# A change to a kernel

A Trainium2 kernel in raw Bass for eight cores. Each change is traced through the code before it is run; then its result is given, and at the end why.

## The inputs

From the reference program:

~~~python
kernel_name = 'mk_prb_d1_jaxref_r4_8de6b6'
~~~

The reference program's inputs, by name, type and shape, before any split over the cores:

~~~text
L0_attn_x: float32 [8, 1024, 256]
L0_attn_Wqkv_w: float32 [768, 256]
L0_attn_Wqkv_b: float32 [768]
L0_attn_gn_w: float32 [256]
L0_attn_gn_b: float32 [256]
L0_attn_out_w: float32 [256, 256]
L0_attn_out_b: float32 [256]
L0_ffn_mix_kernel: float32 [3, 256]
L0_ffn_W1: float32 [9, 256, 64]
L0_ffn_b1: float32 [9, 64]
L0_ffn_W2: float32 [9, 64, 256]
L0_ffn_b2: float32 [9, 256]
L0_ffn_Wo1: float32 [256, 64]
L0_ffn_bo1: float32 [64]
L0_ffn_Wo2: float32 [64, 9]
L0_ffn_bo2: float32 [9]
L0_ffn_gamma: float32 [256]
L0_ffn_beta: float32 [256]
~~~

## The kernel

This version passes the check below. Parts that the changes do not touch are left out, as marked.

~~~python
from contextlib import ExitStack
import concourse.bass as bass
from concourse import mybir
ALU = mybir.AluOpType
ACT = mybir.ActivationFunctionType
F32 = mybir.dt.float32
F32R = mybir.dt.float32r
BF16 = mybir.dt.bfloat16
AX_X = mybir.AxisListType.X
EPS = 1e-5
P = 128
GROUP = 4
GROUPS = 2
PAIRS = 4
TILES = 2 * PAIRS
# ... lines 16 to 18 left out
DH = 8
SPLIT_ROWS = 65
WARM = 13
def columns(E, NJ, D, DC):
    def places(parts):
        at, found = 0, {}
# ... lines 25 to 33 left out
def block_kernel(nc, x, early, late, w1, w2, attn_w, out):
    S, D = x.shape
    DC = D // P
    NJ = w2.shape[1]
    DM = NJ * P // 10
    E = NJ * P // DM - 1
# ... lines 40 to 51 left out
    with ctx:
        def sb(name, shape, dt=F32):
            return ctx.enter_context(nc.sbuf_tensor(name, shape, dt))
        def sem(name):
            return ctx.enter_context(nc.semaphore(name))
# ... lines 57 to 64 left out
        w2_last = sb("w2_last", [P, D], F32R)
        attn_w_sb = sb("attn_w_sb", [P, DC, 5 * D])
        wqkvT, wq, outwT = attn_w_sb[:, :, 0:3 * D], attn_w_sb[:, :, 3 * D:4 * D], attn_w_sb[:, :, 4 * D:5 * D]
# ... lines 68 to 74 stand in the diff
        warm_out = sb("warm_out", [P, 1])
        def part(tile, at, name):
            first, width = at[name]
            return tile[:, first:first + width]
        ident, bq_col, gnw_col, gnb_col, tap, b1_col, bo1_col = [
            part(early_sb, early_at, n) for n in ("ident", "bq", "gnw", "gnb", "tap", "b1", "bo1")]
        path_of, feature_rank, rank, part_rows, bo2, wo2, b2, rows, head_mask, head_mean, beta, out_b, gamma = [
            part(late_sb, late_at, n) for n in (
# ... lines 83 to 100 stand in the diff
        router_h = sb("router_h", [P, GROUPS, GT])
        score = sb("score", [P, GROUP, E])
        best = sb("best", [P, GROUP])
# ... lines 104 to 110 left out
        z_stats = sb("z_stats", [P, TILES, 6])
        z_mv = sb("z_mv", [P, TILES, 2])
        z_var = sb("z_var", [P, TILES])
# ... lines 114 to 128 stand in the diff
        ctx_mean, ctx_bias = ctx_cols[:, :, 0], ctx_cols[:, :, 1]
        head_avg = sb("head_avg", [P, DC])
        dev = sb("dev", [P, DC])
# ... lines 132 to 141 left out
        bank = [ctx.enter_context(nc.psum_tensor(f"ps_bank{i}", [P, 512], F32)) for i in range(8)]
        ps_t = [bank[0], bank[1]]
        ps_ffn = [bank[p % 2] for p in range(PAIRS)]
# ... lines 145 to 151 stand in the diff
        ps_value = bank[3]
        ps_bias = bank[3]
        ps_mask = bank[7]
        ps_h = [bank[i] for i in (5, 6, 0, 1, 5, 6, 5, 6, 5, 6)]
        ps_warm = bank[6]
        def before(n):
            return max((m for m in range(n) if ps_h[m] is ps_h[n]), default=None)
# ... lines 159 to 165 stand in the diff
         path_bias_ready, prep_ready) = [sem(n) for n in (
             "var_ready", "rstd_ready", "x_shift_ready", "xn_even_ready", "xn_odd_ready", "t_ready", "xnT_ready",
             "center_ready", "xm_ready", "xm_hi_ready", "xm_lo_ready", "w1_hi_ready", "w1_lo_ready",
             "w2_hi_ready", "w2_lo_ready", "w2_last_ready", "b1_ready", "bias_done", "path_bias_ready", "prep_ready")]
        (h_ready, router_ready, scores_done, choice_ready, route_done, chosen_ready, masked, hm_hi_ready,
         hm_lo_ready) = [sem(n) for n in (
             "h_ready", "router_ready", "scores_done", "choice_ready", "route_done", "chosen_ready", "masked",
             "hm_hi_ready", "hm_lo_ready")]
        (ffn_ready, z_ready, z_var_ready, z_rstd_ready, attn_ready, x_biased, combined, attn_copied, out_ready,
         late_out_ready, xnT_hi_ready,
# ... lines 176 to 189 stand in the diff
        POOL_LAST = 2
        def chunk(c):
            return slice(P * c, P * (c + 1))
        def pair(p):
            return slice(2 * p, 2 * p + 2)
        def halves(ps, n=512):
            return ps[:, 0:n].rearrange("p (c n) -> p c n", c=DC)
# ... lines 197 to 201 left out
        def _(sp):
            sp.dma_start(x_sb[:, pair(0), :], x_dram[0]).then_inc(x_in[0], 16)
            sp.dma_start(early_sb[:, :], early).then_inc(early_in, 16)
            for p in range(1, PAIRS):
                sp.dma_start(x_sb[:, pair(p), :], x_dram[p]).then_inc(x_in[p], 16)
# ... lines 207 to 210 left out
            for p in (0, 2, 1):
# ... lines 212 to 215 left out
                sp.dma_start(out_dram[p], out_sb[:, pair(p), :]).then_inc(stored, 16)
            for t in range(2):
                sp.wait_ge(late_out_ready, PAIRS - 1 - POOL_LAST + t + 1)
                sp.dma_start(out_dram[PAIRS - 1][:, t, :], out_sb[:, TILES - 2 + t, :]).then_inc(stored, 16)
            sp.wait_ge(stored, 16 * (PAIRS + 1))
        @block.gpsimd
        def _(pool):
            def x_pow(p):
                pool.wait_ge(var_ready, p + 1)
                nc.gpsimd.tensor_tensor(x_rstd[:, pair(p)], x_var[:, pair(p)], minus_half[:, :].to_broadcast([P, 2]),
                                        ALU.pow).then_inc(rstd_ready, 1)
            def w1_low(i):
                pool.wait_ge(w1_hi_ready, i + 1)
                cols = W1_PARTS[i]
                nc.gpsimd.tensor_tensor(w1_lo[:, :, cols], w1_sb[:, :, cols], w1_hi[:, :, cols].bitcast(F32),
                                        ALU.subtract).then_inc(w1_lo_ready, 1)
            def mixed_low(g, c):
                pool.wait_ge(xm_hi_ready, DC * g + c + 1)
                nc.gpsimd.tensor_tensor(xm_lo[:, g, c, :], xm[:, g, c, :], xm_hi[:, g, c, :].bitcast(F32),
                                        ALU.subtract).then_inc(xm_lo_ready, 1)
            def normalise_odd(p):
# ... lines 237 to 243 stand in the diff
                r = DM if j == LAST else P
                pool.wait_ge(hm_hi_ready, m + 1)
                nc.gpsimd.tensor_tensor(hm_lo[g][0:r, j, :], hm[0:r, m % SLOTS, :], hm_hi[g][0:r, j, :].bitcast(F32),
                                        ALU.subtract).then_inc(hm_lo_ready, 1)
            def w2_low():
                pool.wait_ge(w2_hi_ready, 1)
                nc.gpsimd.tensor_tensor(w2_lo[:, :, :], w2_sb[:, 0:LAST, :], w2_hi[:, 0:LAST, :].bitcast(F32),
                                        ALU.subtract).then_inc(w2_lo_ready, 1)
            def head_pow():
                pool.wait_ge(head_var_ready, 1)
                nc.gpsimd.tensor_tensor(head_rstd[:, :], head_var[:, :], minus_half[:, :].to_broadcast([P, DC]),
                                        ALU.pow).then_inc(head_rstd_ready, 1)
            def bias_x(p):
                pool.wait_ge(attn_row_ready, 1)
                nc.gpsimd.tensor_tensor(x_sb[:, pair(p), :], x_sb[:, pair(p), :],
                                        attn_row[:, :].rearrange("p (o n) -> p o n", o=1).to_broadcast([P, 2, D]),
                                        ALU.add).then_inc(x_biased, 1)
            def z_pow(p):
                pool.wait_ge(z_var_ready, p + 1)
                nc.gpsimd.tensor_tensor(z_rstd[:, pair(p)], z_var[:, pair(p)], minus_half[:, :].to_broadcast([P, 2]),
                                        ALU.pow).then_inc(z_rstd_ready, 1)
            def add_attention(p):
                pool.wait_ge(combined, p + 1)
                pool.wait_ge(attn_copied, p + 1)
                nc.gpsimd.tensor_tensor(out_sb[:, pair(p), :], x_sb[:, pair(p), :], attn_sb[:, p, :, :],
                                        ALU.add).then_inc(out_ready, 1)
            pool.wait_ge(half_made, 1)
# ... lines 271 to 301 left out
        def _(act):
            def w1_high(i):
# ... lines 304 to 306 left out
                nc.scalar.activation(w1_hi[:, :, cols], w1_sb[:, :, cols], ACT.Copy).then_inc(w1_hi_ready, 1)
            def w2_high():
                act.wait_ge(w2_in, 16)
                nc.scalar.activation(w2_hi[:, 0:LAST, :], w2_sb[:, 0:LAST, :], ACT.Copy)
                nc.scalar.activation(w2_hi[0:DM, LAST, :], w2_sb[0:DM, LAST, :], ACT.Copy)
                nc.scalar.activation(w2_last[:, :], w2_sb[:, LAST, :], ACT.Copy).then_inc(w2_hi_ready, 1)
            def transposed(p):
# ... lines 314 to 320 stand in the diff
                    nc.scalar.activation(xm[:, g, c, :], xnT[:, c, 1 + GT * g:1 + GT * (g + 1)], ACT.Copy,
                                         scale=tap[:, 1, c:c + 1]).then_inc(center_ready, 1)
            def mixed_high(g, c):
                act.wait_ge(xm_ready, DC * g + c + 1)
                nc.scalar.activation(xm_hi[:, g, c, :], xm[:, g, c, :], ACT.Copy).then_inc(xm_hi_ready, 1)
# ... lines 326 to 329 left out
            def choices(g):
                act.wait_ge(route_done, g + 1)
                nc.scalar.activation(chosen[:, g, :], ps_mask[:, :], ACT.Copy).then_inc(chosen_ready, 1)
            def hidden_high(m):
# ... lines 334 to 336 left out
                if j == LAST:
                    nc.scalar.activation(hm_lo[g][DM:P, j, :], hm[0:DM, m % SLOTS, :], ACT.Copy)
                nc.scalar.activation(hm_hi[g][0:r, j, :], hm[0:r, m % SLOTS, :], ACT.Copy).then_inc(hm_hi_ready, 1)
            def attention_high(g):
                act.wait_ge(xnT_ready, DC * 2 * (g + 1))
                nc.scalar.activation(xnT_hi[:, :, GT * g:GT * (g + 1)], xnT[:, :, 1 + GT * g:1 + GT * (g + 1)],
                                     ACT.Copy).then_inc(xnT_hi_ready, 1)
# ... lines 344 to 353 stand in the diff
            def copy_attention(p):
                act.wait_ge(attn_ready, p + 1)
                nc.scalar.activation(attn_sb[:, p, :, :], halves(ps_attn[p]), ACT.Copy).then_inc(attn_copied, 1)
            act.wait_ge(half_made, 1)
# ... lines 358 to 367 left out
            mixed_high(0, 1)
            center(1)
            w1_high(2)
# ... lines 371 to 389 stand in the diff
            attention_high(1)
            hidden_high(6)
            hidden_high(7)
            hidden_high(8)
            hidden_high(9)
            read(ps_chain, attn_hi[:, :, :], map_out_done, attn_hi_ready)
# ... lines 396 to 398 left out
        def _(dve):
# ... lines 400 to 404 left out
            def link(ins):
                dve.wait_ge(dve_done, done(ins))
            def x_statistics(p):
                dve.wait_ge(x_in[p], 16)
                for t in (2 * p, 2 * p + 1):
                    last = nc.vector.bn_stats(x_stats[:, t, :], x_sb[:, t, :])
                return done(last)
            def x_variance(p, after):
                dve.wait_ge(dve_done, after)
                dve.nop(nofuse=True)
                for t in (2 * p, 2 * p + 1):
                    last = nc.vector.bn_aggr(x_mv[:, t, :], x_stats[:, t, :])
                link(last)
                nc.vector.tensor_scalar(x_var[:, pair(p)], x_mv[:, pair(p), 1], EPS, None, ALU.add)\
                    .then_inc(var_ready, 1)
            def x_offset(p):
                dve.wait_ge(rstd_ready, p + 1)
                nc.vector.scalar_tensor_tensor(x_shift[:, pair(p)], x_mv[:, pair(p), 0], -1.0, x_rstd[:, pair(p)],
                                               ALU.mult, ALU.mult).then_inc(x_shift_ready, 1)
            def normalise_even(p):
# ... lines 425 to 431 stand in the diff
                for c in range(DC):
                    dve.wait_ge(center_ready, DC * g + c + 1)
                    left.append(done(nc.vector.scalar_tensor_tensor(
                        xm[:, g, c, :], xnT[:, c, GT * g:GT * (g + 1)], tap[:, 0, c:c + 1], xm[:, g, c, :],
                        ALU.mult, ALU.add)))
                dve.wait_ge(xnT_ready, DC * min(2 * g + 3, PAIRS))
                for c in range(DC):
                    dve.wait_ge(dve_done, left[c])
                    nc.vector.scalar_tensor_tensor(xm[:, g, c, :], xnT[:, c, 2 + GT * g:2 + GT * (g + 1)],
                                                   tap[:, 2, c:c + 1], xm[:, g, c, :],
                                                   ALU.mult, ALU.add).then_inc(xm_ready, 1)
            def bias_blocks():
# ... lines 444 to 454 stand in the diff
                hi, lo = slice(DM, RK), slice(RL, RL + E)
                for r in (hi, lo):
                    last = nc.vector.tensor_tensor(path_bias[r, :], ps_bias[r, 0:D], b2[r, :], ALU.add)
                link(last)
                for r in (hi, lo):
                    last = nc.vector.tensor_copy(w2_hi[r, LAST, :], path_bias[r, :])
                link(last)
                nc.vector.tensor_tensor(w2_hi[lo, LAST, :], path_bias[lo, :], w2_hi[lo, LAST, :].bitcast(F32),
                                        ALU.subtract).then_inc(path_bias_ready, 1)
            def w2_last_low():
                dve.wait_ge(w2_hi_ready, 1)
                nc.vector.tensor_tensor(w2_last[DM:P, :], w2_sb[DM:P, LAST, :], w2_last[DM:P, :].bitcast(F32),
                                        ALU.subtract).then_inc(w2_last_ready, 1)
            def choose(g):
                dve.wait_ge(scores_done, g + 1)
                link(nc.vector.tensor_tensor(score[:, :, :], ps_mask[:, 0:GROUP * E].rearrange("p (t e) -> p t e", e=E),
                                             bo2.rearrange("p (o e) -> p o e", o=1).to_broadcast([P, GROUP, E]),
                                             ALU.add))
                link(nc.vector.tensor_reduce(best[:, :], score[:, :, :], AX_X, ALU.max))
# ... lines 474 to 476 left out
                link(nc.vector.tensor_tensor(tied[:, :, :], tied[:, :, :],
                                             rank.rearrange("p (o e) -> p o e", o=1).to_broadcast([P, GROUP, E]),
                                             ALU.mult))
                nc.vector.tensor_reduce(choice[:, g, :], tied[:, :, :], AX_X, ALU.max).then_inc(choice_ready, 1)
# ... lines 481 to 484 left out
            def mask(m):
# ... lines 486 to 491 left out
                nc.vector.scalar_tensor_tensor(hm[0:r, m % SLOTS, :], chosen[0:r, g, :], feature_rank[0:r, j:j + 1],
                                               ps_h[n][0:r, :], ALU.is_equal, ALU.mult).then_inc(masked, 1)
            def attention_low(g):
                dve.wait_ge(xnT_hi_ready, g + 1)
                nc.vector.tensor_tensor(xnT_lo[:, :, GT * g:GT * (g + 1)], xnT[:, :, 1 + GT * g:1 + GT * (g + 1)],
# ... lines 497 to 531 stand in the diff
                nc.vector.tensor_copy(ctx_cols[:, :, :], ps_small[:, DC:3 * DC].rearrange("p (c n) -> p c n", n=2))\
                    .then_inc(means_ready, 1)
# ... lines 534 to 541 stand in the diff
                dve.wait_ge(avg_done, 1)
                nc.vector.tensor_copy(head_avg[:, :], ps_small[:, 3 * DC:4 * DC])
                link(nc.vector.tensor_tensor(dev[:, :], ctx_mean, ps_small[:, 3 * DC:4 * DC], ALU.subtract))
                return done(nc.vector.tensor_tensor(dev[:, :], dev[:, :], dev[:, :], ALU.mult))
            def feature_spread(after):
                dve.wait_ge(dve_done, after)
                nc.vector.scalar_tensor_tensor(second[:, :], square_sum[:, :], 1.0 / S, dev[:, :], ALU.mult,
                                               ALU.add).then_inc(second_ready, 1)
            def head_variance():
                dve.wait_ge(var_done, 1)
                nc.vector.tensor_scalar(head_var[:, :], ps_small[:, 4 * DC:5 * DC], EPS, None, ALU.add)\
                    .then_inc(head_var_ready, 1)
            def group_norm():
                dve.wait_ge(head_rstd_ready, 1)
                nc.vector.tensor_tensor(gn_shift[:, :], ctx_bias, head_avg[:, :], ALU.subtract)
                link(nc.vector.tensor_tensor(gn_scale[:, :], head_rstd[:, :], gnw_col, ALU.mult))
                dve.nop(nofuse=True)
                for c in range(DC):
                    last = nc.vector.tensor_scalar(outw_scaled[:, c, :], outwT[:, c, :], gn_scale[:, c:c + 1],
                                                   None, ALU.mult)
                last.then_inc(scaled_ready, 1)
                link(nc.vector.tensor_tensor(gn_shift[:, :], gn_shift[:, :], gn_scale[:, :], ALU.mult))
                nc.vector.tensor_tensor(gn_shift[:, :], gn_shift[:, :], gnb_col, ALU.add).then_inc(shift_ready, 1)
            def matrix_low():
                dve.wait_ge(attn_hi_ready, 1)
                nc.vector.tensor_tensor(attn_lo[:, :, :], halves(ps_chain), attn_hi[:, :, :].bitcast(F32),
                                        ALU.subtract).then_inc(attn_lo_ready, 1)
            def attention_row():
                dve.wait_ge(row_done, 1)
                nc.vector.tensor_tensor(attn_row[:, :], ps_row[:, 0:D], row_bias[:, :], ALU.add)\
                    .then_inc(attn_row_ready, 1)
            def z_rows(p):
# ... lines 574 to 580 stand in the diff
                    last = nc.vector.bn_stats(z_stats[:, 2 * p + t, :], z[:, p % 2, t, :])
                return done(last)
            def z_moments(p, after):
                dve.wait_ge(dve_done, after)
                dve.nop(nofuse=True)
                for t in range(2):
                    last = nc.vector.bn_aggr(z_mv[:, 2 * p + t, :], z_stats[:, 2 * p + t, :])
                link(last)
                nc.vector.tensor_scalar(z_var[:, pair(p)], z_mv[:, pair(p), 1], EPS, None, ALU.add)\
                    .then_inc(z_var_ready, 1)
                for t in range(2):
                    last = nc.vector.scalar_tensor_tensor(z[:, p % 2, t, :], z[:, p % 2, t, :],
                                                          z_mv[:, 2 * p + t, 0:1], gamma, ALU.subtract, ALU.mult)
                return done(last)
            def combine(p, after):
# ... lines 596 to 598 left out
                dve.nop(nofuse=True)
                for t in range(2 * p, 2 * p + 2):
                    last = nc.vector.scalar_tensor_tensor(x_sb[:, t, :], z[:, p % 2, t % 2, :], z_rstd[:, t:t + 1],
                                                          x_sb[:, t, :], ALU.mult, ALU.add)
                last.then_inc(combined, 1)
            def final(p, parts):
# ... lines 605 to 607 left out
                for t in range(0, 2, n):
                    tiles = slice(2 * p + t, 2 * p + t + n)
                    nc.vector.tensor_tensor(out_sb[:, tiles, :], halves(ps_attn[p])[:, t:t + n, :], x_sb[:, tiles, :],
# ... lines 611 to 616 stand in the diff
            after = [x_statistics(0)]
            x_variance(0, after[0])
# ... lines 619 to 630 left out
            dve.wait_ge(early_in, 16)
            nc.vector.tensor_copy(ident_bf[:, :], ident)
# ... lines 633 to 655 stand in the diff
            feature_means()
            mask(5)
# ... lines 658 to 683 left out
        def _(pe):
            mm = nc.tensor.matmul
            def split_mm(ps, parts, started=False, ended=True):
                todo = [(a, r) for lh, ll, rh, rl in parts for a, r in ((lh, rh), (lh, rl), (ll, rh))]
                for i, (a, r) in enumerate(todo):
                    last = mm(ps, a, r, start=(i == 0 and not started), stop=(i == len(todo) - 1 and ended))
                return last
            def square(ps, lhs, rhs):
                for m in range(DC):
                    for c in range(DC):
                        last = mm(ps[:, D * m:D * (m + 1)], lhs(c, m), rhs(c), start=(c == 0), stop=(c == DC - 1))
                return last
            def transposes(p):
                pe.wait_ge(xn_even_ready, p + 1)
                pe.wait_ge(xn_odd_ready, p + 1)
                if p >= 2:
                    pe.wait_ge(xnT_ready, DC * (p - 1))
                for c in range(DC):
                    for t in range(2):
                        last = nc.tensor.transpose(ps_t[p % 2][:, PT * c + P * t:PT * c + P * (t + 1)],
                                                   xn[:, 2 * p + t, chunk(c)], ident)
                last.then_inc(t_ready, 1)
# ... lines 706 to 712 stand in the diff
                        last = mm(ps_bias[at:at + E, 0:D], b1_blocks[0:r, j, :], w2_sb[0:r, j, :],
# ... lines 714 to 722 stand in the diff
                    pe.wait_ge(masked, MASKS.index(before(n)) + 1)
                elif n >= 2:
                    pe.wait_ge(xnT_ready, DC * PAIRS)
                for c in range(DC):
                    pe.wait_ge(xm_hi_ready, DC * g + c + 1)
                    mm(ps_h[n][:, :], w1_hi[:, c, chunk(j)], xm_hi[:, g, c, :], start=(c == 0), stop=False)
                    pe.wait_ge(w1_lo_ready, w1_part(j))
                    mm(ps_h[n][:, :], w1_lo[:, c, chunk(j)], xm_hi[:, g, c, :], start=False, stop=False)
            def hidden_end(n):
                g, j = ORDER[n]
                for c in range(DC):
                    pe.wait_ge(xm_lo_ready, DC * g + c + 1)
                    last = mm(ps_h[n][:, :], w1_hi[:, c, chunk(j)], xm_lo[:, g, c, :], start=False,
                              stop=(c == DC - 1))
                last.then_inc(h_ready, 1)
            def hidden(n):
                hidden_begin(n)
                hidden_end(n)
# ... lines 741 to 756 left out
            def ffn(p, t):
# ... lines 758 to 767 left out
                ps, hi, lo = ps_ffn[p][:, D * t:D * (t + 1)], hm_hi[g], hm_lo[g]
                split_mm(ps, [(hi[:, j, toks], lo[:, j, toks], w2_hi[:, j, :], w2_lo[:, j, :])
                              for j in range(LAST)], ended=False)
                mm(ps, hi[:, LAST, toks], w2_hi[:, LAST, :], start=False, stop=False)
                last = mm(ps, lo[:, LAST, toks], w2_last[:, :], start=False, stop=True)
                if t == 1:
                    last.then_inc(ffn_ready, 1)
            def attention(p):
# ... lines 776 to 782 left out
                for t in range(2):
                    toks = slice(P * (2 * p + t), P * (2 * p + t + 1))
                    last = split_mm(ps_attn[p][:, D * t:D * (t + 1)],
# ... lines 786 to 848 stand in the diff
                    last = mm(ps_small[:, DC + 2 * c:DC + 2 * (c + 1)], kv[:, c, :], q_cols[:, c, :], start=True,
# ... lines 850 to 858 stand in the diff
            def head_spread():
                pe.wait_ge(second_ready, 1)
# ... lines 861 to 866 stand in the diff
                pe.wait_ge(shift_ready, 1)
                for c in range(DC):
                    last = mm(ps_row[:, 0:D], gn_shift[:, c:c + 1].to_broadcast([P, P]), outwT[:, c, :],
                              start=(c == 0), stop=(c == DC - 1))
                last.then_inc(row_done, 1)
            pe.wait_ge(warm_made, 1)
            for _i in range(WARM):
                mm(ps_warm[:, :], warm[:, 0:P], warm[:, :], start=True, stop=True)
            pe.wait_ge(early_in, 16)
            transposes(0)
            gram_tile(0)
            transposes(1)
            gram_tile(1)
            gram_tile(2)
# ... lines 881 to 910 stand in the diff
            hidden(6)
            head_spread()
            hidden(7)
            ffn(0, 0)
            ffn(0, 1)
            hidden(8)
            hidden(9)
# ... lines 918 to 921 left out
            for p in range(2, PAIRS):
                ffn(p, 0)
                ffn(p, 1)
            for p in range(PAIRS):
                attention(p)
def kernel(**inputs):
# ... lines 928 to 932 left out
    B, S, D = a["attn_x"].shape
    E, DM = a["ffn_b1"].shape
    NJ = (E + 1) * DM // P
    LAST = NJ - 1
    DC = D // P
# ... lines 938 to 958 left out
    part_rows = np.zeros((P, 1), f)
# ... lines 960 to 971 left out
    late = packed(late_places, {
        "path_of": path_of.reshape(NJ, P, E).transpose(1, 0, 2).reshape(P, NJ * E),
        "feature_rank": as_cols(feature_rank), "rank": np.tile(np.arange(E, 0, -1, dtype=f), (P, 1)),
        "part_rows": part_rows, "bo2": np.tile(a["ffn_bo2"], (P, 1)), "wo2": at_rows(E, [(DM, a["ffn_Wo2"])]),
        "b2": at_rows(D, [(DM, a["ffn_b2"]), (DM + 32, a["ffn_b2"])]),
        "rows": np.tile(a["attn_Wqkv_b"][D:], (P, 1)), "head_mask": same_head, "head_mean": same_head / DH,
# ... lines 978 to 997 left out
~~~

## The check

Each version is built for the chip and then run in the instruction-level simulator with its race detector on. The run must end, and the outputs must be finite and agree with the reference within bounds. A version can fail by a data race, a semaphore race, a deadlock, NaN or inf, wrong values, a read of memory that it has not written, or a refusal by the build. The simulator fills memory that was never written with NaN and refuses most reads of bytes that still belong to an earlier tile.

## Change 1, to the kernel above

~~~diff
--- before.py
+++ after.py
@@ -68,7 +68,6 @@
         b1_blocks = sb("b1_blocks", [P, NJ, E])
         path_bias = sb("path_bias", [P, D])
         ident_bf = sb("ident_bf", [P, P], BF16)
-        bk_parts = sb("bk_parts", [SPLIT_ROWS, D], F32R)
         row_bias = sb("row_bias", [P, D])
         minus_half = sb("minus_half", [P, 1])
         warm = sb("warm", [P, 512], BF16)
@@ -83,18 +82,17 @@
                 "path_of", "feature_rank", "rank", "part_rows", "bo2", "wo2", "b2", "rows", "head_mask",
                 "head_mean", "beta", "out_b", "gamma")]
         tap = tap.rearrange("p (j c) -> p j c", c=DC)
-        bk_row, bv_row = rows[0:SPLIT_ROWS, 0:D], rows[0:SPLIT_ROWS, D:2 * D]
+        bk_rows, bv_rows = rows[:, 0:D], rows[:, D:2 * D]
         x_sb = sb("x_sb", [P, TILES, D])
         x_stats = sb("x_stats", [P, TILES, 6])
         x_mv = sb("x_mv", [P, TILES, 2])
         x_var = sb("x_var", [P, TILES])
         x_rstd = sb("x_rstd", [P, TILES])
         x_shift = sb("x_shift", [P, TILES])
-        xn = sb("xn", [P, TILES, D])
+        xn = sb("xn", [P, TILES, D + 1])
         xnT = sb("xnT", [P, DC, S + 2])
         xnT_hi = sb("xnT_hi", [P, DC, S], F32R)
         xnT_lo = sb("xnT_lo", [P, DC, S], F32R)
-        col_sum = sb("col_sum", [P, DC, PAIRS])
         xm = sb("xm", [P, GROUPS, DC, GT])
         xm_hi = sb("xm_hi", [P, GROUPS, DC, GT], F32R)
         xm_lo = sb("xm_lo", [P, GROUPS, DC, GT], F32R)
@@ -114,15 +112,19 @@
         z_rstd = sb("z_rstd", [P, TILES])
         out_sb = x_sb
         tok_sum = sb("tok_sum", [P, DC])
-        sum_rows = sb("sum_rows", [SPLIT_ROWS, 2, D], F32R)
-        v_row = sb("v_row", [SPLIT_ROWS, D])
-        v_parts = sb("v_parts", [SPLIT_ROWS, D], F32R)
+        minus_mean = sb("minus_mean", [P, DC])
+        sum_rows = sb("sum_rows", [P, D])
+        mean_value = sb("mean_value", [P, D])
         gram = sb("gram", [P, DC, D])
-        gram_v = sb("gram_v", [P, DC, D])
+        gram_qv = sb("gram_qv", [P, DC, 2 * DC, P + 1])
+        bk_picked = sb("bk_picked", [P, DC, P])
+        bk_col = sb("bk_col", [P, DC])
+        key_sum = sb("key_sum", [P, DC])
+        kv_full = sb("kv_full", [P, DC, P])
         kv = sb("kv", [P, DC, P])
+        query_gram = sb("query_gram", [P, DC, P + 1])
         mapT = sb("mapT", [P, DC, D])
-        map_ = sb("map_", [P, DC, D])
-        quad = sb("quad", [P, DC, D])
+        quad = sb("quad", [P, DC, P])
         square_sum = sb("square_sum", [P, DC])
         q_cols = sb("q_cols", [P, DC, 2])
         ctx_cols = sb("ctx_cols", [P, DC, 2])
@@ -145,7 +147,10 @@
         ps_gram = bank[2]
         ps_turned = bank[4]
         ps_row = bank[2]
-        ps_map = bank[2]
+        ps_gram_qv = [bank[4], bank[2]]
+        ps_kv = bank[3]
+        ps_query = bank[4]
+        ps_quad = bank[2]
         ps_small = bank[3]
         ps_attn = [bank[2 + p % 2] for p in range(PAIRS)]
         ps_chain = bank[4]
@@ -159,7 +164,7 @@
         x_in = [sem(f"x_in{p}") for p in range(PAIRS)]
         early_in, late_in, w1_in, w2_in, attn_w_in = [
             sem(n) for n in ("early_in", "late_in", "w1_in", "w2_in", "attn_w_in")]
-        warm_made, half_made = sem("warm_made"), sem("half_made")
+        warm_made, half_made, ones_made = sem("warm_made"), sem("half_made"), sem("ones_made")
         dve_done = sem("dve_done")
         (var_ready, rstd_ready, x_shift_ready, xn_even_ready, xn_odd_ready, t_ready, xnT_ready, center_ready, xm_ready,
          xm_hi_ready, xm_lo_ready, w1_hi_ready, w1_lo_ready, w2_hi_ready, w2_lo_ready, w2_last_ready, b1_ready, bias_done,
@@ -176,14 +181,14 @@
          xnT_lo_ready) = [sem(n) for n in (
              "ffn_ready", "z_ready", "z_var_ready", "z_rstd_ready", "attn_ready", "x_biased", "combined", "attn_copied",
              "out_ready", "late_out_ready", "xnT_hi_ready", "xnT_lo_ready")]
-        (tok_sum_ready, sum_row_done, sum_parts_ready, v_row_done, v_parts_ready, gram_done,
-         gram_ready, gram_upper_ready, gram_turned, gram_v_done, gram_v_ready, kv_done, kv_ready, mapT_done, mapT_ready, map_done,
-         map_ready, q_sum_done, q_cols_ready, means_done, means_ready, quad_done, second_ready, avg_done, var_done, head_var_ready,
+        (gram_done, tok_sum_ready, spread_done, sum_rows_ready, value_done, value_ready, bk_ready,
+         gram_ready, gram_upper_ready, gram_turned, gram_qv_done, gram_qv_ready, kv_done, query_done, query_ready, kv_ready,
+         mapT_done, mapT_ready, q_cols_ready, means_done, means_ready, quad_done, second_ready, avg_done, var_done, head_var_ready,
          head_rstd_ready, shift_ready, scaled_ready, map_out_done, attn_hi_ready, attn_lo_ready, row_done,
          attn_row_ready) = [sem(n) for n in (
-             "tok_sum_ready", "sum_row_done", "sum_parts_ready", "v_row_done", "v_parts_ready", "gram_done",
-             "gram_ready", "gram_upper_ready", "gram_turned", "gram_v_done", "gram_v_ready", "kv_done", "kv_ready",
-             "mapT_done", "mapT_ready", "map_done", "map_ready", "q_sum_done", "q_cols_ready", "means_done", "means_ready", "quad_done",
+             "gram_done", "tok_sum_ready", "spread_done", "sum_rows_ready", "value_done", "value_ready", "bk_ready",
+             "gram_ready", "gram_upper_ready", "gram_turned", "gram_qv_done", "gram_qv_ready", "kv_done", "query_done",
+             "query_ready", "kv_ready", "mapT_done", "mapT_ready", "q_cols_ready", "means_done", "means_ready", "quad_done",
              "second_ready", "avg_done", "var_done", "head_var_ready", "head_rstd_ready", "shift_ready",
              "scaled_ready", "map_out_done", "attn_hi_ready", "attn_lo_ready", "row_done", "attn_row_ready")]
         stored = sem("stored")
@@ -237,7 +242,7 @@
                 pool.wait_ge(x_shift_ready, p + 1)
                 pool.nop(nofuse=True)
                 t = 2 * p + 1
-                nc.gpsimd.tensor_scalar(xn[:, t, :], x_sb[:, t, :], x_rstd[:, t:t + 1], x_shift[:, t:t + 1],
+                nc.gpsimd.tensor_scalar(xn[:, t, 0:D], x_sb[:, t, :], x_rstd[:, t:t + 1], x_shift[:, t:t + 1],
                                         ALU.mult, ALU.add).then_inc(xn_odd_ready, 1)
             def hidden_low(m):
                 g, j = ORDER[MASKS[m]]
@@ -314,7 +319,7 @@
                 act.wait_ge(t_ready, p + 1)
                 for c in range(DC):
                     nc.scalar.activation(xnT[:, c, 1 + PT * p:1 + PT * (p + 1)], ps_t[p % 2][:, PT * c:PT * (c + 1)],
-                                         ACT.Copy, accum_out=col_sum[:, c, p:p + 1]).then_inc(xnT_ready, 1)
+                                         ACT.Copy).then_inc(xnT_ready, 1)
             def center(g):
                 act.wait_ge(xnT_ready, DC * 2 * (g + 1))
                 for c in range(DC):
@@ -344,10 +349,20 @@
             def read(ps, dst, done, ready):
                 act.wait_ge(done, 1)
                 nc.scalar.activation(dst, halves(ps), ACT.Copy).then_inc(ready, 1)
-            def gram_upper():
-                act.wait_ge(gram_done, 1)
-                nc.scalar.activation(gram[:, 0, :], ps_gram[:, 0:D], ACT.Copy).then_inc(gram_upper_ready, 1)
-                nc.scalar.activation(gram[:, 1, P:D], ps_gram[:, D + P:2 * D], ACT.Copy)
+            def token_rows():
+                act.wait_ge(spread_done, 1)
+                nc.scalar.activation(sum_rows[:, :], ps_chain[:, 0:D], ACT.Copy).then_inc(sum_rows_ready, 1)
+            def gram_queries_values():
+                for m in range(DC):
+                    act.wait_ge(gram_qv_done, m + 1)
+                    nc.scalar.activation(gram_qv[:, m, :, 0:P],
+                                         ps_gram_qv[m][:, :].rearrange("p (a n) -> p a n", n=P),
+                                         ACT.Copy).then_inc(gram_qv_ready, 1)
+            def query_products():
+                act.wait_ge(query_done, 1)
+                nc.scalar.activation(query_gram[:, :, :],
+                                     ps_query[:, 0:DC * (P + 1)].rearrange("p (c n) -> p c n", n=P + 1),
+                                     ACT.Copy).then_inc(query_ready, 1)
             def gram_lower():
                 act.wait_ge(gram_turned, 1)
                 nc.scalar.activation(gram[:, 1, 0:P], ps_turned[:, 0:P], ACT.Copy).then_inc(gram_ready, 1)
@@ -371,19 +386,19 @@
             router(0)
             mixed_high(1, 0)
             mixed_high(1, 1)
-            gram_upper()
+            token_rows()
             choices(0)
             gram_lower()
             hidden_high(0)
             router(1)
-            read(ps_chain, gram_v[:, :, :], gram_v_done, gram_v_ready)
+            gram_queries_values()
             hidden_high(1)
             hidden_high(2)
+            query_products()
             w2_high()
             choices(1)
-            read(ps_map, map_[:, :, :], map_done, map_ready)
+            read(ps_chain, mapT[:, :, :], mapT_done, mapT_ready)
             hidden_high(3)
-            read(ps_chain, mapT[:, :, :], mapT_done, mapT_ready)
             attention_high(0)
             hidden_high(4)
             hidden_high(5)
@@ -425,7 +440,7 @@
                 dve.wait_ge(x_shift_ready, p + 1)
                 dve.nop(nofuse=True)
                 t = 2 * p
-                nc.vector.tensor_scalar(xn[:, t, :], x_sb[:, t, :], x_rstd[:, t:t + 1], x_shift[:, t:t + 1],
+                nc.vector.tensor_scalar(xn[:, t, 0:D], x_sb[:, t, :], x_rstd[:, t:t + 1], x_shift[:, t:t + 1],
                                         ALU.mult, ALU.add).then_inc(xn_even_ready, 1)
             def mix(g):
                 left = []
@@ -444,11 +459,12 @@
                 nc.vector.tensor_tensor(b1_blocks[:, :, :], path_of.rearrange("p (j e) -> p j e", e=E),
                                         b1_col.rearrange("p (j a) -> p j a", a=1).to_broadcast([P, NJ, E]),
                                         ALU.mult).then_inc(b1_ready, 1)
-            def constants():
-                link(nc.vector.tensor_scalar(bk_parts[:, :], bk_row, part_rows[0:SPLIT_ROWS, :], float(S),
-                                             ALU.mult, ALU.mult))
-                nc.vector.scalar_tensor_tensor(bk_parts[64:65, :], bk_row[64:65, :], float(S),
-                                               bk_parts[64:65, :].bitcast(F32), ALU.mult, ALU.subtract)
+            def key_bias():
+                for c in range(DC):
+                    last = nc.vector.scalar_tensor_tensor(bk_picked[:, c, :], bk_rows[:, chunk(c)], 1.0, ident, ALU.mult,
+                                                          ALU.mult, accum_out=bk_col[:, c:c + 1])
+                last.then_inc(bk_ready, 1)
+            def row_biases():
                 nc.vector.tensor_tensor(row_bias[:, :], beta, out_b, ALU.add).then_inc(prep_ready, 1)
             def path_biases():
                 dve.wait_ge(bias_done, 1)
@@ -497,35 +513,42 @@
                                         xnT_hi[:, :, GT * g:GT * (g + 1)].bitcast(F32),
                                         ALU.subtract).then_inc(xnT_lo_ready, 1)
             def token_sum():
-                dve.wait_ge(xnT_ready, DC * PAIRS)
-                nc.vector.tensor_reduce(tok_sum[:, :], col_sum[:, :, :], AX_X, ALU.add).then_inc(tok_sum_ready, 1)
-            def sum_parts():
-                dve.wait_ge(sum_row_done, 1)
-                s_row = ps_chain[:, 0:D]
-                nc.vector.tensor_scalar(sum_rows[:, 0, :], s_row[0:SPLIT_ROWS, :], part_rows[0:SPLIT_ROWS, :], None,
-                                        ALU.mult)
-                link(nc.vector.tensor_scalar(sum_rows[:, 1, :], s_row[0:SPLIT_ROWS, :], -1.0 / S, None, ALU.mult))
-                nc.vector.tensor_tensor(sum_rows[64:65, 0, :], s_row[64:65, :], sum_rows[64:65, 0, :].bitcast(F32),
-                                        ALU.subtract)
-                nc.vector.scalar_tensor_tensor(sum_rows[32:33, 1, :], s_row[32:33, :], -1.0 / S,
-                                               sum_rows[32:33, 1, :].bitcast(F32), ALU.mult,
-                                               ALU.subtract).then_inc(sum_parts_ready, 1)
-            def mean_value():
-                dve.wait_ge(v_row_done, 1)
-                link(nc.vector.scalar_tensor_tensor(v_row[:, :], ps_value[0:SPLIT_ROWS, 0:D], 1.0 / S, bv_row,
-                                                    ALU.mult, ALU.add))
-                link(nc.vector.tensor_copy(v_parts[:, :], v_row[:, :]))
-                nc.vector.tensor_tensor(v_parts[32:33, :], v_row[32:33, :], v_parts[32:33, :].bitcast(F32),
-                                        ALU.subtract).then_inc(v_parts_ready, 1)
+                dve.wait_ge(gram_done, 1)
+                sums = ps_gram[:, D:D + P + 2:P + 1]
+                nc.vector.tensor_scalar(minus_mean[:, :], sums, -1.0 / S, None, ALU.mult)
+                nc.vector.tensor_copy(tok_sum[:, :], sums).then_inc(tok_sum_ready, 1)
+                for c in range(DC):
+                    nc.vector.tensor_copy(gram_qv[:, c, :, P], ps_gram[:, D + (P + 1) * c:D + (P + 1) * c + 1]
+                                          .to_broadcast([P, 2 * DC]))
+            def centre_gram():
+                dve.wait_ge(sum_rows_ready, 1)
+                dve.nop(nofuse=True)
+                nc.vector.scalar_tensor_tensor(gram[:, 0, :], sum_rows[:, :], minus_mean[:, 0:1], ps_gram[:, 0:D],
+                                               ALU.mult, ALU.add).then_inc(gram_upper_ready, 1)
+                nc.vector.scalar_tensor_tensor(gram[:, 1, P:D], sum_rows[:, P:D], minus_mean[:, 1:2],
+                                               ps_gram[:, D + 1:D + 1 + P], ALU.mult, ALU.add).then_inc(gram_upper_ready, 1)
+            def value_mean():
+                dve.wait_ge(value_done, 1)
+                nc.vector.scalar_tensor_tensor(mean_value[:, :], ps_value[:, 0:D], 1.0 / S, bv_rows, ALU.mult,
+                                               ALU.add).then_inc(value_ready, 1)
             def head_blocks():
                 dve.wait_ge(kv_done, 1)
-                nc.vector.tensor_tensor(kv[:, :, :], halves(ps_chain, DC * P),
+                dve.wait_ge(bk_ready, 1)
+                link(nc.vector.scalar_tensor_tensor(key_sum[:, :], bk_col[:, :], float(S), ps_kv[:, P:2 * (P + 1):P + 1],
+                                                    ALU.mult, ALU.add))
+                dve.wait_ge(value_ready, 1)
+                dve.nop(nofuse=True)
+                for c in range(DC):
+                    last = nc.vector.scalar_tensor_tensor(kv_full[:, c, :], mean_value[:, chunk(c)], key_sum[:, c:c + 1],
+                                                          ps_kv[:, (P + 1) * c:(P + 1) * c + P], ALU.mult, ALU.add)
+                link(last)
+                nc.vector.tensor_tensor(kv[:, :, :], kv_full[:, :, :],
                                         head_mask.rearrange("p (o n) -> p o n", o=1).to_broadcast([P, DC, P]),
                                         ALU.mult).then_inc(kv_ready, 1)
             def query_columns():
-                dve.wait_ge(q_sum_done, 1)
+                dve.wait_ge(query_ready, 1)
                 nc.vector.tensor_copy(q_cols[:, :, 1], bq_col)
-                nc.vector.scalar_tensor_tensor(q_cols[:, :, 0], ps_small[:, 0:DC], 1.0 / S, bq_col, ALU.mult,
+                nc.vector.scalar_tensor_tensor(q_cols[:, :, 0], query_gram[:, :, P], 1.0 / S, bq_col, ALU.mult,
                                                ALU.add).then_inc(q_cols_ready, 1)
             def feature_means():
                 dve.wait_ge(means_done, 1)
@@ -534,8 +557,8 @@
             def quadratic():
                 dve.wait_ge(quad_done, 1)
                 for c in range(DC):
-                    last = nc.vector.scalar_tensor_tensor(quad[:, c, :], ps_chain[:, D * c:D * (c + 1)], 1.0,
-                                                          mapT[:, c, :], ALU.mult, ALU.mult,
+                    last = nc.vector.scalar_tensor_tensor(quad[:, c, :], ps_quad[:, chunk(c)], 1.0,
+                                                          kv[:, c, :], ALU.mult, ALU.mult,
                                                           accum_out=square_sum[:, c:c + 1])
                 return done(last)
             def deviations():
@@ -574,7 +597,7 @@
                 dve.wait_ge(ffn_ready, p + 1)
                 if p >= 2:
                     dve.wait_ge(combined, p - 1)
-                nc.vector.tensor_tensor(z[:, p % 2, :, :], halves(ps_ffn[p]), xn[:, pair(p), :],
+                nc.vector.tensor_tensor(z[:, p % 2, :, :], halves(ps_ffn[p]), xn[:, pair(p), 0:D],
                                         ALU.add).then_inc(z_ready, 1)
                 dve.wait_ge(z_ready, p + 1)
                 for t in range(2):
@@ -611,6 +634,7 @@
                                             ALU.add).then_inc(late_out_ready, 1)
             nc.vector.memset(warm[:, :], 0.0).then_inc(warm_made, 1)
             nc.vector.memset(minus_half[:, :], -0.5).then_inc(half_made, 1)
+            nc.vector.memset(xn[:, :, D:D + 1], 1.0).then_inc(ones_made, 1)
             for at in (0, S + 1):
                 nc.vector.memset(xnT[:, :, at:at + 1], 0.0)
             nc.vector.memset(w2_hi[DM:P, LAST, :].bitcast(F32), 0.0)
@@ -633,23 +657,24 @@
             x_offset(3)
             normalise_even(3)
             mix(0)
+            mix(1)
             token_sum()
             dve.wait_ge(late_in, 16)
             bias_blocks()
-            constants()
-            sum_parts()
-            mix(1)
+            key_bias()
+            centre_gram()
+            value_mean()
             choose(0)
-            mean_value()
             path_rows(0)
             mask(0)
             mask(1)
             path_biases()
             mask(2)
+            row_biases()
             choose(1)
+            query_columns()
             head_blocks()
             mask(3)
-            query_columns()
             w2_last_low()
             path_rows(1)
             mask(4)
@@ -706,7 +731,7 @@
             def bias_products():
                 pe.wait_ge(b1_ready, 1)
                 pe.wait_ge(w2_in, 16)
-                pe.wait_ge(v_parts_ready, 1)
+                pe.wait_ge(value_ready, 1)
                 for j in range(NJ):
                     r = DM if j == LAST else P
                     for at in (DM, RL):
@@ -714,9 +739,16 @@
                                   start=(j == 0), stop=(j == LAST), skip_group_check=True)
                 last.then_inc(bias_done, 1)
             def gram_tile(t):
-                for c in range(DC):
-                    mm(ps_gram[:, D * c + P * c:D * (c + 1)], xn[:, t, chunk(c)], xn[:, t, P * c:D],
-                       start=(t == 0 and c == 0), stop=False, skip_group_check=True)
+                if t == 0:
+                    pe.wait_ge(ones_made, 1)
+                at = 0
+                for c in range(DC):
+                    n = D + 1 - P * c
+                    last = mm(ps_gram[:, at:at + n], xn[:, t, chunk(c)], xn[:, t, P * c:D + 1],
+                              start=(t == 0 and c == 0), stop=(t == TILES - 1 and c == DC - 1), skip_group_check=True)
+                    at += n
+                if t == TILES - 1:
+                    last.then_inc(gram_done, 1)
             def hidden_begin(n):
                 g, j = ORDER[n]
                 if before(n) is not None:
@@ -786,63 +818,49 @@
                                     [(xnT_hi[:, c, toks], xnT_lo[:, c, toks], attn_hi[:, c, :], attn_lo[:, c, :])
                                      for c in range(DC)])
                 last.then_inc(attn_ready, 1)
-            def sum_row():
+            def token_spread():
                 pe.wait_ge(tok_sum_ready, 1)
                 for c in range(DC):
-                    last = nc.tensor.transpose(ps_chain[0:SPLIT_ROWS, chunk(c)],
-                                               tok_sum[:, c:c + 1].to_broadcast([P, SPLIT_ROWS]), ident)
-                last.then_inc(sum_row_done, 1)
+                    last = nc.tensor.transpose(ps_chain[:, chunk(c)], tok_sum[:, c:c + 1].to_broadcast([P, P]), ident)
+                last.then_inc(spread_done, 1)
             def value_row():
                 pe.wait_ge(attn_w_in, 16)
                 for c in range(DC):
-                    last = mm(ps_value[0:SPLIT_ROWS, 0:D], tok_sum[:, c:c + 1].to_broadcast([P, SPLIT_ROWS]),
+                    last = mm(ps_value[:, 0:D], tok_sum[:, c:c + 1].to_broadcast([P, P]),
                               wqkvT[:, c, 2 * D:3 * D], start=(c == 0), stop=(c == DC - 1))
-                last.then_inc(v_row_done, 1)
-            def centre_gram():
-                pe.wait_ge(sum_parts_ready, 1)
-                for c in range(DC):
-                    last = mm(ps_gram[:, D * c + P * c:D * (c + 1)], sum_rows[:, 0, chunk(c)], sum_rows[:, 1, P * c:D],
-                              start=False, stop=(c == DC - 1), skip_group_check=True)
-                last.then_inc(gram_done, 1)
+                last.then_inc(value_done, 1)
             def gram_transpose():
                 pe.wait_ge(gram_upper_ready, 1)
                 nc.tensor.transpose(ps_turned[:, 0:P], gram[:, 0, P:D], ident).then_inc(gram_turned, 1)
-            def gram_values():
+            def gram_queries_values():
                 pe.wait_ge(gram_ready, 1)
-                pe.wait_ge(v_parts_ready, 1)
+                pe.wait_ge(gram_upper_ready, 2)
                 for m in range(DC):
                     for c in range(DC):
-                        mm(ps_chain[:, D * m:D * (m + 1)], gram[:, c, chunk(m)], wqkvT[:, c, 2 * D:3 * D],
-                           start=(c == 0), stop=False)
-                    last = mm(ps_chain[:, D * m:D * (m + 1)], sum_rows[:, 0, chunk(m)], v_parts[:, :], start=False,
-                              stop=True)
-                last.then_inc(gram_v_done, 1)
+                        last = mm(ps_gram_qv[m][:, :], gram[:, c, chunk(m)],
+                                  wqkvT.rearrange("p c (a n) -> p c a n", n=D)[:, c, 0:3:2, :],
+                                  start=(c == 0), stop=(c == DC - 1))
+                    last.then_inc(gram_qv_done, 1)
             def keys_values():
-                pe.wait_ge(gram_v_ready, 1)
-                pe.wait_ge(prep_ready, 1)
-                for m in range(DC):
-                    for c in range(DC):
-                        mm(ps_chain[:, chunk(m)], wqkvT[:, c, D + P * m:D + P * (m + 1)], gram_v[:, c, chunk(m)],
-                           start=(c == 0), stop=False)
-                    last = mm(ps_chain[:, chunk(m)], bk_parts[:, chunk(m)], v_parts[:, chunk(m)], start=False, stop=True)
-                last.then_inc(kv_done, 1)
-            def maps():
-                pe.wait_ge(kv_ready, 1)
-                for m in range(DC):
-                    for c in range(DC):
-                        last = mm(ps_map[:, D * m + P * c:D * m + P * (c + 1)], wq[:, c, chunk(m)], kv[:, c, :],
-                                  start=True, stop=True)
-                last.then_inc(map_done, 1)
-                for c in range(DC):
-                    last = mm(ps_chain[:, D * c:D * (c + 1)], kv[:, c, :], wq[:, c, :], start=True, stop=True)
-                last.then_inc(mapT_done, 1)
-            def query_sums():
+                pe.wait_ge(gram_qv_ready, DC)
                 pe.wait_ge(path_bias_ready, 1)
                 for m in range(DC):
                     for c in range(DC):
-                        last = mm(ps_small[:, m:m + 1], wqkvT[:, c, chunk(m)], tok_sum[:, c:c + 1], start=(c == 0),
-                                  stop=(c == DC - 1))
-                last.then_inc(q_sum_done, 1)
+                        last = mm(ps_kv[:, (P + 1) * m:(P + 1) * (m + 1)], wqkvT[:, c, D + P * m:D + P * (m + 1)],
+                                  gram_qv[:, c, DC + m, :], start=(c == 0), stop=(c == DC - 1))
+                last.then_inc(kv_done, 1)
+                for m in range(DC):
+                    for c in range(DC):
+                        last = mm(ps_query[:, (P + 1) * m:(P + 1) * (m + 1)], wqkvT[:, c, chunk(m)],
+                                  gram_qv[:, c, m, :], start=(c == 0), stop=(c == DC - 1))
+                last.then_inc(query_done, 1)
+            def maps():
+                pe.wait_ge(kv_ready, 1)
+                pe.wait_ge(q_cols_ready, 1)
+                pe.wait_ge(query_ready, 1)
+                for c in range(DC):
+                    last = mm(ps_chain[:, D * c:D * (c + 1)], kv[:, c, :], wq[:, c, :], start=True, stop=True)
+                last.then_inc(mapT_done, 1)
             def means():
                 pe.wait_ge(q_cols_ready, 1)
                 for c in range(DC):
@@ -850,9 +868,9 @@
                               stop=True)
                 last.then_inc(means_done, 1)
             def quadratic_form():
-                pe.wait_ge(map_ready, 1)
-                pe.wait_ge(mapT_ready, 1)
-                square(ps_chain, lambda c, m: map_[:, c, chunk(m)], lambda c: gram[:, c, :]).then_inc(quad_done, 1)
+                for c in range(DC):
+                    last = mm(ps_quad[:, chunk(c)], query_gram[:, c, 0:P], kv[:, c, :], start=True, stop=True)
+                last.then_inc(quad_done, 1)
             def head_average():
                 pe.wait_ge(means_ready, 1)
                 mm(ps_small[:, 3 * DC:4 * DC], head_mean, ctx_mean, start=True, stop=True).then_inc(avg_done, 1)
@@ -861,6 +879,7 @@
                 mm(ps_small[:, 4 * DC:5 * DC], head_mean, second[:, :], start=True, stop=True).then_inc(var_done, 1)
             def output_map():
                 pe.wait_ge(scaled_ready, 1)
+                pe.wait_ge(mapT_ready, 1)
                 square(ps_chain, lambda c, m: mapT[:, c, chunk(m)], lambda c: outw_scaled[:, c, :])\
                     .then_inc(map_out_done, 1)
             def output_row():
@@ -881,30 +900,27 @@
             transposes(2)
             gram_tile(3)
             transposes(3)
-            for t in range(4, 7):
+            for t in range(4, 8):
                 gram_tile(t)
-            sum_row()
             hidden_begin(0)
-            gram_tile(7)
             hidden_begin(1)
+            token_spread()
             hidden_end(0)
             hidden_end(1)
             value_row()
             scores(0)
-            centre_gram()
             hidden(2)
             route(0)
             gram_transpose()
             hidden(3)
             bias_products()
-            gram_values()
+            gram_queries_values()
             scores(1)
             hidden(4)
             keys_values()
-            query_sums()
             route(1)
+            hidden(5)
             maps()
-            hidden(5)
             means()
             quadratic_form()
             head_average()
~~~

### Trace

1. Hunks in order, with D=256, DC=2, P=128.
 - Buffers: `bk_parts`, `col_sum`, `v_row`, `v_parts`, `gram_v` and `map_` go. `xn` gets a 257th column. `gram_qv`, `bk_picked`, `key_sum`, `kv_full`, `query_gram`, `minus_mean` and `mean_value` arrive.
 - PSUM: `ps_gram_qv` is banks 4 and 2, `ps_kv` bank 3, `ps_query` bank 4, `ps_quad` bank 2.
 - Semaphores: `ones_made`, `spread_done`, `value_*`, `gram_qv_*`, `query_*`, `bk_ready` and others replace old ones.
 - Pool and DVE: normalisation writes `xn[:, t, 0:D]`.
 - ACT: no `accum_out`; `token_rows`, `gram_queries_values` and `query_products` are added, and the `mapT` read moves.
 - DVE: `key_bias`, `row_biases`, `token_sum`, `centre_gram`, `value_mean`, `head_blocks` and `query_columns` change, and `mix(1)` moves up.
 - PE: the Gram carries a ones column; spread, products, maps and the quadratic form are rewritten, and `hidden(5)` precedes `maps`.

2. Gram layout. For c=0, n=257 at columns 0..256. For c=1, n=129 at 257..385. The total of 386 fits a 512-column bank. Sums sit at 256 and 385; `ps_gram[:, D:D+P+2:P+1]` is 256:386:129, which gives exactly those two. The lower block `D + 1:D + 1 + P` is 257..384. Does c=1 at t=0 accumulate on stale data, having no start? The Trainium skill's PSUM page says `first_mm` clears the bits of the whole bank, so the first flagless write overwrites. The single start at t=0, c=0 covers it, and no other PE write enters bank 2 before tile 7.

3. The ones column. `memset(xn[:, :, D:D + 1], 1.0)` increments `ones_made`, and PE waits for it before tile 0. Pool and DVE write only 0:D, and `z_rows` reads 0:D. No reader gets an unwritten byte.

4. `token_sum` waits `gram_done`, incremented by tile 7's last matmul. `minus_mean` has no increment, but `centre_gram` reads it as a pointer scalar. The chain is the later `tok_sum` copy, `tok_sum_ready`, PE spread, `spread_done`, ACT, `sum_rows_ready`, then the DVE wait. ACT's and DVE's queues are strict FIFO, so `minus_mean` has landed first. The same order covers the two column-P copies into `gram_qv`, which lie before both `gram_upper_ready` increments.

5. Bank 2: can PE overwrite the Gram while DVE reads it? The next writer is `gram_queries_values` m=1, behind `pe.wait_ge(gram_upper_ready, 2)`; the second increment is on DVE's last read of that bank. Bank 4: spread is read by ACT before `sum_rows_ready`, which precedes the transpose through `gram_upper_ready`; the transposed block is read before `gram_ready`, which precedes m=0. Both reuses are ordered.

6. `gram_queries_values`: the rhs picks a=0 and a=2 of three 256-column parts, 2×256=512 elements against a 512-column output. The limit of 512 is met exactly. The moving pattern has two free dims; the count agrees, and the builder's shape test is not printed. ACT copies [P,4,128] with `gram_qv_done` 1, then 2, reading bank 4 while PE may write bank 2. Different banks do not collide.

7. `keys_values` waits `gram_qv_ready` 2 and `path_bias_ready`. Bank 3's earlier contents are `ps_value` (read before `value_ready`, awaited by `bias_products`) and `ps_bias` (read before `path_bias_ready`). Columns for m=0 are 0..128 and for m=1 129..257; the key sums are 128 and 257, matching `P:2 * (P + 1):P + 1`. `ps_query` in bank 4 follows ACT's bank-4 read through `gram_qv_ready`.

8. Values. Centred Gram gives Wk·G·Wv; adding (Wk·s + S·bk) times the mean value gives the full key-value sum. `bk_rows` holds the bias on all 128 rows by `np.tile`, so the product with `ident` picks the diagonal, making `bk_col`. `kv_full` uses `mean_value[:, chunk(c)]` and the matching `key_sum` column. That agrees.

9. The quadratic form: `ps_quad` is (query Gram · kv)[q, n], multiplied by `kv[q, n]` and summed over the free index n, while the variance of feature n needs the sum over q. Is this a wrong axis? `second` goes only into `mm(..., head_mean, second)`, which averages partitions within a head, and `head_mask` zeroes `kv` outside a head. The sum over q and n in a head is the same in either order. It closes; the dropped off-diagonal chunk blocks also meet only zeros.

10. `head_blocks`: `bk_col` has a `bk_ready` wait, `key_sum` has `link`, and `mean_value` has `value_ready`. Each instruction has one PSUM tensor input. PE touches bank 3 again only in `means`, after `maps` has waited `kv_ready`.

11. `maps` writes bank 4 after `query_ready`. `quadratic_form` lost its map waits: its inputs `query_gram` and `kv` were awaited in `maps` on the same queue, and bank 2's last reader was behind `gram_qv_ready` 2. `output_map` now has `pe.wait_ge(mapT_ready, 1)` before overwriting bank 4. `output_row` in bank 2 waits `shift_ready`, behind DVE's quadratic read.

12. Deadlock. PE blocks at `token_spread` until DVE finishes `mix(1)`; that needs ACT `center(1)`, which precedes `router(0)`. Next, ACT blocks at `query_products` on `query_done`. PE then needs `hidden(4)` and `path_bias_ready`; DVE's `path_biases` precedes `mask(2)`, so it does not need `query_ready`. Later `choose(1)` needs `scores(1)`, which PE issues before `keys_values`. Then `query_columns` and `head_blocks` free `maps`; PE's `route(1)` and `hidden(5)` ahead of it need `choice_ready` and an earlier mask. ACT `choices(1)` follows `route(1)`. The `mapT` read needs `maps`, whose waits precede `mask(3)`. No cycle appears. Pool's order is left out: `w2_low` now waits longer, and no printed line makes `query_done` need Pool work after it.

13. `prep_ready` has lost its printed waiter. `row_bias` is read by `attention_row` after `row_done`, which PE reaches through `shift_ready`, a later DVE increment, so it stays ordered.

14. Space: `gram_qv` is 4128 bytes and `gram_v` was 2048. With all additions and removals the sum falls by about 960 bytes per partition, so no space problem is added.

15. Weighing: no fault was found. The riskiest access is the reuse of bank 4 through spread, transpose, `gram_qv`, query and map, closed by `gram_upper_ready`, `gram_ready`, `gram_qv_ready`, `query_ready` and `mapT_ready` waits. The residual risk is the unprinted Pool order and the builder's treatment of the [2, 256] moving operand. The forecast is a pass.

Verdict before the run: it passes the check (chance of passing: 82 in 100).

### Result

The version passed the check. It also gave the right result on a Trainium2 chip.

## Why change 1 passed

A near version failed with a data race:

~~~text
RaceCondition: Single-core race (core 0)
READ(minus_mean) without proper synchronization with prior op WRITE(minus_mean) which is DVE instruction #45, but this READ is only synchronized with DVE instructions through #44.
Prior Instruction I-332 : DVE TensorScalarPtr out=[dt.float32@minus_mean_set:[[2, 128], [1, 2]]] in=[dt.float32@ps_bank2_set+256:[[512, 128], [129, 2]], -0.0009765625] op0=AluOpType.mult reverse0=False op1=AluOpType.bypass reverse1=False apply_transpose=False is_tensor_scalar_addr=False is_scalar_tensor_tensor=False is_tensor_tensor_scan=False negate_second_output=False 
[cut]
~~~

From that version to this one (the hunks that bear on the fault; 4 others are left out):

~~~diff
--- before.py
+++ after.py
@@ -516,6 +516,6 @@
                 dve.wait_ge(gram_done, 1)
                 sums = ps_gram[:, D:D + P + 2:P + 1]
+                nc.vector.tensor_scalar(minus_mean[:, :], sums, -1.0 / S, None, ALU.mult)
                 nc.vector.tensor_copy(tok_sum[:, :], sums).then_inc(tok_sum_ready, 1)
-                nc.vector.tensor_scalar(minus_mean[:, :], sums, -1.0 / S, None, ALU.mult)
                 for c in range(DC):
                     nc.vector.tensor_copy(gram_qv[:, c, :, P], ps_gram[:, D + (P + 1) * c:D + (P + 1) * c + 1]
~~~

The near version broke at `minus_mean` in `token_sum`. It carries no increment, and `centre_gram` reads it on the same engine as a pointer scalar.

The only wait in `centre_gram` in front of that read is `dve.wait_ge(sum_rows_ready, 1)`; the one DVE wait printed between the write and it, `dve.wait_ge(late_in, 16)`, is for a load. Its chain goes back through ACT, the PE spread and `tok_sum_ready` to `nc.vector.tensor_copy(tok_sum[:, :], sums).then_inc(tok_sum_ready, 1)`. That chain covers DVE work up to this copy and nothing later. Here the `tensor_scalar` that writes `minus_mean` stands before the copy, so it is covered.

In the near version the two lines are swapped. The message gives the write as DVE instruction #45, with the read synchronized only through #44. #44 is likely the `tok_sum` copy that carries the increment.

The deciding rule is in the message: a wait orders a read only after the instructions its chain reaches. The Trainium skill's VectorE page adds that the drain after an operation does not make a same-engine read after write safe.

The column copies into `gram_qv` still follow the increment. They are ordered for PE by `pe.wait_ge(gram_upper_ready, 2)`, whose increments come later on DVE. Whether the swapped order would give wrong values on a chip is not run.

The trace in hindsight. The forecast was right. Step 4 decided it: it named the missing increment on `minus_mean` and followed the chain from the `tok_sum` copy to the `centre_gram` wait, which is the place where the near version fails.

Step 10 is false in "PE touches bank 3 again only in `means`": `head_average` and `head_spread` also write `ps_small`, which is bank 3, and `attention` writes bank 3 for odd `p` through `ps_attn`. Its "Each instruction has one PSUM tensor input" should say at most one, since the `head_mask` product reads only SBUF. `means` is merely the first, and it follows the `kv_ready` wait, so the conclusion stands.

The recount of step 14 gives 11296 bytes removed and 10336 added, so the fall of 960 holds. Columns 256 and 385, and 128 and 257, also hold.

Steps 6 and 12 left open the shape test on the moving operand and the unprinted Pool order; the pass settles both.

To carry over. When a raw kernel writes a DVE scalar without its own increment and reads it back after a round trip through other engines, check that the write stands before the instruction whose increment starts that round trip.
